# Gated sparsemax cross-attention layer followed by a capacity-limited mixture-of-experts feed-forward

A Trainium2 kernel in raw Bass, and a series of changes to it. Each change is traced through the code, then its result is given.

The kernel normalises 2048 token rows, attends from them to a 77-row context with 16 heads, and then sends the rows through routed experts of limited capacity. Attention runs in 8 chunks of 128 rows for each of two batch entries `s`: the tensor engine writes scores to `S[s]`, the scalar engine takes their positive part, and the tensor engine sums that per head into the single bank `X[s]`. The vector engine reads `X[s]`, forms a threshold step, and the tensor engine turns it through `XT[s]` and subtracts it from `S[s]`. The first pass takes 6 steps with a fitted starting guess, and a general pass of 32 steps follows if the residual is too large. All order between engines comes from counted semaphores such as `q.relu[s]`, `q.sum[s]`, `q.step[s]`, `q.stc[s]`, `q.x1[s]` and `q.res[s]`.

## The inputs

The reference program's inputs, by name, type and shape:

~~~text
x: float32 [2, 1024, 256]
ctx_1024: float32 [2, 77, 256]
g_xattn: float32 [1]
g_ffn: float32 [1]
L0_xattn_Wq: float32 [256, 256]
L0_xattn_bq: float32 [256]
L0_xattn_Wk: float32 [256, 256]
L0_xattn_bk: float32 [256]
L0_xattn_Wv: float32 [256, 256]
L0_xattn_bv: float32 [256]
L0_xattn_Wo: float32 [256, 256]
L0_xattn_bo: float32 [256]
L0_ffn_router_w: float32 [8, 256]
L0_ffn_w1: float32 [8, 256, 1024]
L0_ffn_b1: float32 [8, 1024]
L0_ffn_w2: float32 [8, 1024, 256]
L0_ffn_b2: float32 [8, 256]
~~~

## The kernel

This version passes the check below. Parts that the changes do not touch are left out, as marked.

~~~python
from contextlib import ExitStack
import numpy as np
import concourse.bass as bass
from concourse import mybir
ALU = mybir.AluOpType
ACT = mybir.ActivationFunctionType
F32 = mybir.dt.float32
BF16 = mybir.dt.bfloat16
FP16 = mybir.dt.float16
I32 = mybir.dt.int32
U32 = mybir.dt.uint32
AX_X = mybir.AxisListType.X
P = 128
B = 2
T = 1024
N = B * T
D = 256
DH = D // P
H = 16
HD = D // H
HH = H // DH
L = 77
E = 8
F = 1024
FT = F // P
CAP = -(-3 * N // (2 * E))
CT = CAP // P
NCH = N // P
CB = T // P
KT = -(-HH * L // P)
KW = KT * P
W = DH * KW
NT = DH * KT
EPS = 1e-5
PIECES = ((0, 4), (4, NT))
COARSE = 4
FINE = 2
GENERAL = 32
LIMIT = 1e-10
GUESS = (0.0497, -0.1, 0.22)
C_ID = 0
C_TRI = C_ID + P
C_ONE = C_TRI + P
C_HEAD = C_ONE + P
C_IND = C_HEAD + HH
C_IOTA = C_IND + NT * H
C_REV = C_IOTA + E
C_BASE = C_REV + E
C_ROW = C_BASE + E
C_ALL = C_ROW + 1
def constants():
    c = np.zeros((P, C_ALL), np.float32)
    neg = np.zeros((2 * H, W), np.float32)
    r = np.arange(P)
    c[:, C_ID:C_ID + P] = np.eye(P)
    c[:, C_TRI:C_TRI + P] = r[:, None] < r[None, :]
    c[:, C_ONE:C_ONE + P] = 1
    c[:, C_HEAD:C_HEAD + HH] = r[:, None] // HD == np.arange(HH)
    hk = np.arange(KW)
    head = np.where(hk < HH * L, hk // L, -1)
    sel = (np.arange(L)[:, None] == np.where(head >= 0, hk % L, -1)).astype(np.float32)
    for g in range(DH):
        hg = np.where(head >= 0, head + g * HH, -1)
        ind = hg.reshape(KT, P).T[:, :, None] == np.arange(H)
        c[:, C_IND + g * KT * H:C_IND + (g + 1) * KT * H] = ind.reshape(P, KT * H)
        neg[:, g * KW:(g + 1) * KW] = np.where(hg[None, :] == np.arange(2 * H)[:, None] % H, -1, 0)
    c[:, C_IOTA:C_IOTA + E] = np.arange(E)
    c[:, C_REV:C_REV + E] = E - np.arange(E)
    c[:, C_BASE:C_BASE + E] = np.arange(E) * CAP
    c[:, C_ROW] = E * CAP + r
    return {"cst": c, "sel": sel, "neg": neg}
class Link:
    def __init__(self, eng, sem):
        self.eng, self.sem, self.n, self.base = eng, sem, 0, 0
    def at(self, base):
        self.base, self.n = base, 0
    def __call__(self, ins):
        self.n += 1
        ins.then_inc(self.sem, 1)
        self.eng.wait_ge(self.sem, self.base + self.n)
def flamingo_layer(nc, x_d, ctx_d, gx_d, gf_d, wq_d, bq_d, wk_d, bk_d, wv_d, bv_d, wo_d, bo_d,
                   rw_d, w1_d, b1_d, w2_d, b2_d, cst_d, sel_d, neg_d, out_d):
    with ExitStack() as ctx:
        def sb(name, shape, dt=F32):
            return ctx.enter_context(nc.sbuf_tensor(name, shape, dt))
        def psum(name, shape, dt=F32):
            return ctx.enter_context(nc.psum_tensor(name, shape, dt))
        def sem(name):
            return ctx.enter_context(nc.semaphore(name))
        def sems(name, n=B):
            return [sem(f"{name}{i}") for i in range(n)]
        cst = sb("cst", [P, C_ALL])
        ident = cst[:, C_ID:C_ID + P]
        identb = sb("identb", [P, P], BF16)
        trib = sb("trib", [P, P], BF16)
        onesb = sb("onesb", [P, P], BF16)
        ones_row = cst[0:1, C_ONE:C_ONE + P]
        ind32 = cst[:, C_IND:C_IND + NT * H].rearrange("p (t h) -> p t h", t=NT)
        indb = sb("indb", [P, NT, H], BF16)
        indh = sb("indh", [P, NT, H], FP16)
        negb = sb("negb", [P, W], BF16)
        nega = sb("nega", [P, W], BF16)
        wq = sb("wq", [P, DH, D])
        wk = sb("wk", [P, DH, D])
        wv = sb("wv", [P, DH, D])
        wo = sb("wo", [P, DH, D])
        rows = sb("rows", [8, P])
        bcol = sb("bcol", [P, 4])
        bqs = sb("bqs", [P, DH])
# ... lines 110 to 125 left out
        KB = sb("KB", [P, B, W])
        VB = sb("VB", [P, B, NT, P])
        x = sb("x", [P, NCH, D])
        x1 = sb("x1", [P, NCH, D])
        stats = sb("stats", [P, NCH, 6])
        mv = sb("mv", [P, NCH, 2])
        sd = sb("sd", [P, NCH])
# ... lines 133 to 170 left out
        buf_d = nc.dram_tensor("dispatch_rows", [E * CAP + P, D], F32).ap()
        eo_d = nc.dram_tensor("expert_rows", [E * CAP, D], F32).ap()
        S = [psum(f"S{s}", [P, 3 * 512]) for s in range(B)]
        X = [psum(f"X{s}", [P, 512]) for s in range(B)]
        XT = [X[s][0:2 * H, 64:128].bitcast(BF16) for s in range(B)]
        s_cst = sem("s_cst")
        s_x = sems("s_x", 4)
        s_wk = sem("s_wk")
        s_w = sem("s_w")
# ... lines 180 to 237 left out
        class Attention:
            def __init__(self, name, steps):
                self.general, self.steps = name == "g", steps
                self.score = sems(name + "_score")
                self.relu = sems(name + "_relu")
# ... lines 243 to 245 left out
                self.stT = sems(name + "_stT")
                self.stc = sems(name + "_stc")
                self.fin = sems(name + "_fin")
                self.res = sems(name + "_res")
                self.o = sems(name + "_o")
                self.oc = sems(name + "_oc")
# ... lines 252 to 254 left out
                self.link = sem(name + "_link")
                self.SC = 2 * (steps + 1)
                self.MK = 2 * (steps - (not self.general))
                self.SM = steps + 1
            def masked(self, k):
                return self.general or k > 0
            def fine(self, k):
                return self.general or k >= COARSE
            def rows(self, k):
                return 2 * H if self.fine(k) else H
            def masks(self, k):
                return 2 * k if self.general else 2 * (k - 1)
            def loop(self, eng, body):
                if self.general:
                    with eng.Fori(0, self.steps) as k:
                        body(k)
                else:
                    for k in range(self.steps):
                        body(k)
        first = Attention("a", COARSE + FINE)
        general = Attention("g", GENERAL)
        def unless_converged(eng):
            eng.wait_ge(s_flag, 1)
            return eng.If(eng.value_load(flagi[0:1, 0:1], min_val=0, max_val=1) > 0)
# ... lines 279 to 282 left out
        def _(sp):
# ... lines 284 to 288 left out
            for k in range(4):
                sp.dma_start(x[:, 4 * k:4 * k + 4, :], x_v[:, 4 * k:4 * k + 4, :]).then_inc(s_x[k], 16)
            sp.dma_start(wq[:], halves(wq_d)).then_inc(s_w, 16)
            sp.dma_start(wo[:], halves(wo_d)).then_inc(s_w, 16)
# ... lines 293 to 297 left out
            def load_w1(e, s):
                sp.dma_start(w1[:, s], w1_d[bass.ds(e, 1)].rearrange("a (k p) f -> p (a k) f", p=P)).then_inc(s_w1[s], 16)
            def load_w2(e, s):
                sp.dma_start(w2[:, s], w2_d[bass.ds(e, 1)].rearrange("a (k p) d -> p (a k) d", p=P)).then_inc(s_w2[s], 16)
                sp.dma_start(b2b[:, s, :], b2_d[bass.ds(e, 1), :].to_broadcast([P, D])).then_inc(s_b2[s], 16)
            def load_rows(e, s):
                sp.dma_start(bufr[:, s], buf_d[bass.ds(e * CAP, CAP), :].rearrange("(c p) d -> p c d", p=P)).then_inc(s_buf[s], 16)
# ... lines 305 to 310 left out
            def store(e, s):
                sp.wait_ge(s_eoc, CT * (e + 2))
                sp.dma_start(eo_d[bass.ds(e * CAP, CAP), :].rearrange("(c p) d -> p c d", p=P), eo[:, s]).then_inc(s_eod[s], 16)
# ... lines 314 to 352 left out
        def _(act):
            for s in range(B):
                act.sem_inc(s_qc[s], 1)
                act.sem_inc(s_n2p[s], 1)
                for q in (first, general):
                    act.sem_inc(q.relu[s], q.SC)
            act.sem_inc(s_ge, FT)
# ... lines 360 to 380 left out
            def turned_input(i, s):
                act.wait_ge(s_xt[s], i + 2)
                nc.scalar.copy(xnT[:, s].rearrange("p k t -> p (k t)"), X[s][:, 0:D]).then_inc(s_xc[s], 1)
            def queries(i, s):
                act.wait_ge(s_qp[s], i + 1)
                nc.scalar.activation(qT[:, 0, bass.ds(i * P + T * s, P)], S[s][:, 0:P], ACT.Identity,
                                     bias=bqs[:, 0:1], scale=HD ** -0.5)
                nc.scalar.activation(qT[:, 1, bass.ds(i * P + T * s, P)], S[s][:, P:2 * P], ACT.Identity,
                                     bias=bqs[:, 1:2], scale=HD ** -0.5).then_inc(s_qc[s], 1)
# ... lines 390 to 397 left out
            def attend(q):
                def relu(i, s, k, out):
                    for n, (a, b) in enumerate(PIECES):
                        act.wait_ge(q.score[s], q.SC * i + 2 * k + n + 1)
                        nc.scalar.activation(out[:, s, a * P:b * P], S[s][:, a * P:b * P], ACT.Relu).then_inc(q.relu[s], 1)
                with act.Fori(0, CB) as i:
                    def step(k):
                        for s in range(B):
                            relu(i, s, k, r16)
                    q.loop(act, step)
                    for s in range(B):
                        relu(i, s, q.steps, r32)
                    for s in range(B):
                        act.wait_ge(q.o[s], i + 1)
                        nc.scalar.copy(oT[:, s].rearrange("p g t -> p (g t)"), S[s][:, 512:512 + D]).then_inc(q.oc[s], 1)
            attend(first)
            with unless_converged(act):
                attend(general)
            act.wait_ge(s_var, 2)
            nc.scalar.activation(sd[:], mv[:, :, 1], ACT.Sqrt, bias=eps[:, 0:1]).then_inc(s_sd, 1)
# ... lines 418 to 423 left out
            act.wait_ge(s_sh, 1)
            nc.scalar.activation(t3[:].rearrange("p c e -> p (c e)"), t3[:].rearrange("p c e -> p (c e)"), ACT.Exp).then_inc(s_ex, 1)
            with act.Fori(0, E) as e:
                for f in range(FT):
                    act.wait_ge(s_h, FT * e + f + 1)
                    nc.scalar.activation(hT[:, f, :], S[0][:, (f % 2) * 512:(f % 2) * 512 + CAP], ACT.Gelu,
                                         bias=b1T[:, bass.ds(FT * e + f, 1)]).then_inc(s_ge, 1)
        @block.vector
        def _(dve):
            for s in range(B):
                dve.sem_inc(s_lgc[s], 1)
                for q in (first, general):
                    dve.sem_inc(q.x1[s], 1)
                    dve.sem_inc(q.res[s], 1)
            dve.sem_inc(s_btc, DH)
            dve.sem_inc(s_eoc, CT)
            link = Link(dve, s_vl)
            nc.vector.memset(eps[:], EPS)
            nc.vector.memset(off[:], 0.0)
            nc.vector.memset(nega[:], 0.0)
            nc.vector.memset(negb[:], 0.0)
            link(nc.vector.memset(partsT[:], 0.0))
            dve.wait_ge(s_cst, 16)
            nc.vector.tensor_copy(identb[:], ident)
            nc.vector.tensor_copy(trib[:], cst[:, C_TRI:C_TRI + P])
            nc.vector.tensor_copy(onesb[:], cst[:, C_ONE:C_ONE + P])
            nc.vector.tensor_copy(indb[:], ind32)
            link(nc.vector.tensor_copy(indh[:], ind32))
            def norm_scales():
                for c in range(NCH):
                    ins = nc.vector.bn_aggr(mv[:, c, :], stats[:, c, :])
                ins.then_inc(s_var, 1)
            for k in range(4):
                dve.wait_ge(s_x[k], 16)
                for c in range(4 * k, 4 * k + 4):
                    ins = nc.vector.bn_stats(stats[:, c, :], x[:, c, :])
            link(ins)
            norm_scales()
            dve.wait_ge(s_smT, 1)
            nc.vector.tensor_copy(bcol[:], X[0][:, 0:4])
            nc.vector.tensor_copy(rwT[:].rearrange("p k e -> p (k e)"), X[0][:, 8:8 + DH * E])
            link(nc.vector.tensor_copy(b1T[:], X[0][:, 64:64 + E * FT]))
            nc.vector.tensor_scalar(bqs[:], bcol[:, 0:DH], HD ** -0.5, None, ALU.mult).then_inc(s_smc, 1)
            dve.wait_ge(s_kp, 1)
            for n in range(B * DH):
                b, g = divmod(n, DH)
                ins = nc.vector.tensor_scalar(kT[:, b, g, :], S[0][:, n * P:n * P + L], bcol[:, DH + g:DH + g + 1], None,
                                              ALU.add, ALU.add, accum_out=ksum[:, n:n + 1])
            link(ins)
            link(nc.vector.tensor_scalar(ksum[:], ksum[:], 1.0 / L, None, ALU.mult))
            for n in range(B * DH):
                b, g = divmod(n, DH)
                ins = nc.vector.tensor_scalar(kT[:, b, g, :], kT[:, b, g, :], ksum[:, n:n + 1], None, ALU.subtract)
            ins.then_inc(s_kc, 1)
            dve.wait_ge(s_kc, 1)
            dve.wait_ge(s_kb, 1)
            for n in range(B * DH):
                b, g = divmod(n, DH)
                nc.vector.tensor_tensor(KB[:, b, g * KW:g * KW + HH * L].rearrange("p (h l) -> p h l", h=HH),
                                        kT[:, b, g, :].unsqueeze(1).to_broadcast([P, HH, L]),
                                        cst[:, C_HEAD:C_HEAD + HH].unsqueeze(2).to_broadcast([P, HH, L]), ALU.mult)
            for g in range(DH):
                dve.wait_ge(s_sp, g + 1)
                for b in range(B):
                    ins = nc.vector.tensor_tensor(
                        VB[:, b, g * KT:(g + 1) * KT, :].rearrange("p t (h d) -> p t h d", d=HD),
                        S[g][:, 0:KT * D].rearrange("p (t b h d) -> p t b h d", b=B, d=HD, h=HH)[:, :, b],
                        ind32[:, g * KT:(g + 1) * KT, g * HH:(g + 1) * HH].unsqueeze(3).to_broadcast([P, KT, HH, HD]), ALU.mult)
            ins.then_inc(s_vc, 1)
            dve.wait_ge(s_tg, 1)
            nc.vector.tensor_scalar(bob[:], bob[:], tg[:, 0:1], None, ALU.mult).then_inc(s_bob, 1)
            dve.wait_ge(s_neg, 16)
            nc.vector.tensor_copy(negb[0:2 * H, :], neg32[:])
            link(nc.vector.tensor_copy(nega[0:H, :], neg32[0:H, :]))
            dve.wait_ge(s_sd, 1)
            link(nc.vector.reciprocal(rs[:], sd[:]))
            with dve.Fori(0, CB) as i:
                for s in range(B):
                    c = i + CB * s
                    dve.wait_ge(s_xt[s], i + 1)
                    nc.vector.tensor_scalar(xn[:, s:s + 1, :], x[:, bass.ds(c, 1), :], mv[:, bass.ds(c, 1), 0:1].squeeze(2),
                                            rs[:, bass.ds(c, 1)], ALU.subtract, ALU.mult).then_inc(s_xn[s], 1)
            def attend(q):
                link = Link(dve, q.link)
                fine_links, coarse_links, guess_links, end_links = 3, 2, 1, 2
                per_chunk = B * (end_links + (q.steps * fine_links if q.general else
                                              guess_links + (COARSE - 1) * coarse_links + FINE * fine_links))
                def mask(i, s, k, n):
                    if not q.masked(k):
                        return
                    cols = slice(PIECES[n][0] * P, PIECES[n][1] * P)
                    dve.wait_ge(q.relu[s], q.SC * (i + 1) + 2 * k + n + 1)
                    ins = nc.vector.tensor_scalar(msk[:, s, cols], r16[:, s, cols], 0.0, None, ALU.is_gt)
                    if q.fine(k):
                        ins = nc.vector.scalar_tensor_tensor(rlo[:, s, cols], S[s][:, cols], 0.0, r16[:, s, cols],
                                                             ALU.max, ALU.subtract)
                    ins.then_inc(q.mask[s], 1)
                def newton(i, s, k, before):
                    link.at(per_chunk * i + before)
                    dve.wait_ge(q.sum[s], q.SM * i + k + 1)
                    total, count = X[s][:, 0:H], X[s][:, H:2 * H]
                    if not q.masked(k):
                        link(nc.vector.tensor_scalar(step[:, s, :], total, GUESS[0], GUESS[1], ALU.mult, ALU.add))
                        nc.vector.tensor_scalar(parts[:, s, 0:H], step[:, s, :], GUESS[2], None, ALU.min).then_inc(q.step[s], 1)
                    else:
                        link(nc.vector.tensor_scalar(cnt[:, s, :], count, 1.0, None, ALU.max))
                        link(nc.vector.reciprocal(cnt[:, s, :], cnt[:, s, :]))
                        if not q.fine(k):
                            nc.vector.scalar_tensor_tensor(parts[:, s, 0:H], total, -1.0, cnt[:, s, :],
                                                           ALU.add, ALU.mult).then_inc(q.step[s], 1)
                        else:
                            nc.vector.scalar_tensor_tensor(parts[:, s, 0:H], total, -1.0, cnt[:, s, :], ALU.add, ALU.mult)
                            link(nc.vector.scalar_tensor_tensor(step[:, s, :], total, -1.0, cnt[:, s, :], ALU.add, ALU.mult))
                            nc.vector.tensor_tensor(parts[:, s, H:2 * H], step[:, s, :], parts[:, s, 0:H],
                                                    ALU.subtract).then_inc(q.step[s], 1)
                    return link.n
                def turned(i, s, k):
                    dve.wait_ge(q.stT[s], q.steps * i + k + 1)
                    nc.vector.tensor_copy(partsT[0:q.rows(k), s, :], XT[s][0:q.rows(k), :]).then_inc(q.stc[s], 1)
                with dve.Fori(0, CB) as i:
                    if q.general:
                        with dve.Fori(0, q.steps) as k:
                            for s in range(B):
                                mask(i, s, k, 0)
                                mask(i, s, k, 1)
                                assert newton(i, s, k, B * fine_links * k + fine_links * s) == fine_links
                                turned(i, s, k)
                        before = B * fine_links * q.steps
                    else:
                        before = 0
                        for k in range(q.steps):
                            for s in range(B):
                                mask(i, s, k, 1)
                                before += newton(i, s, k, before)
                                if (s, k) != (B - 1, q.steps - 1):
                                    mask(i, 1 - s, k + s, 0)
                                turned(i, s, k)
                    link.at(per_chunk * i + before)
                    for s in range(B):
# ... lines 563 to 567 left out
                    for s in range(B):
                        c = i + CB * s
                        dve.wait_ge(q.y[s], i + 1)
                        if not q.general:
                            dve.wait_ge(s_xb, B * i + s + 1)
                        nc.vector.scalar_tensor_tensor(x1[:, bass.ds(c, 1), :], S[s][:, 1024:1024 + D].unsqueeze(1), tg[:, 0:1],
                                                       x[:, bass.ds(c, 1), :], ALU.mult, ALU.add).then_inc(q.x1[s], 1)
                    for s in range(B):
                        dve.wait_ge(q.sum[s], q.SM * (i + 1))
                        nc.vector.tensor_scalar(step[:, s, :], X[s][:, 0:H], -1.0, None, ALU.add).then_inc(q.res[s], 1)
                    for s in range(B):
                        c = i + CB * s
                        dve.wait_ge(q.x1[s], i + 2)
                        nc.vector.bn_stats(stats[:, bass.ds(c, 1), :].squeeze(1), x1[:, bass.ds(c, 1), :].squeeze(1)).then_inc(q.st, 1)
                    for s in range(B):
                        dve.wait_ge(q.res[s], i + 2)
                        link(nc.vector.tensor_tensor(rest[:, s, :], step[:, s, :], step[:, s, :], ALU.mult))
                        link(nc.vector.tensor_tensor(off[:, s, :], off[:, s, :], rest[:, s, :], ALU.max))
                    assert q.general or link.n + before == per_chunk
                dve.wait_ge(q.st, NCH)
            dve.wait_ge(s_zero, 32)
# ... lines 589 to 593 left out
            with unless_converged(dve):
                attend(general)
            norm_scales()
            dve.wait_ge(s_sd, 2)
            link(nc.vector.reciprocal(rs[:], sd[:]))
            def norm(i, s):
                c = i + CB * s
                dve.wait_ge(s_n2t[s], i + 1)
                dve.wait_ge(s_n2p[s], i + 1)
                nc.vector.tensor_scalar(xn[:, s:s + 1, :], x1[:, bass.ds(c, 1), :], mv[:, bass.ds(c, 1), 0:1].squeeze(2),
                                        rs[:, bass.ds(c, 1)], ALU.subtract, ALU.mult).then_inc(s_n2[s], 1)
            def logits(i, s):
                dve.wait_ge(s_lgp[s], i + 1)
                nc.vector.tensor_copy(lg[:, bass.ds(i + CB * s, 1), :], S[s][:, 0:E].unsqueeze(1)).then_inc(s_lgc[s], 1)
# ... lines 608 to 660 left out
        def _(pe):
            mm = nc.tensor.matmul
            def acc(out, lhsT, rhs, first):
                return mm(out, lhsT, rhs, start=first, stop=True, skip_group_check=True)
            for s in range(B):
                pe.sem_inc(s_xt[s], 1)
                pe.sem_inc(s_n2t[s], 1)
            pe.wait_ge(s_cst, 16)
            pe.wait_ge(s_ctx, 16)
            for b in range(B):
                for k in range(DH):
                    n = b * DH + k
                    last = nc.tensor.transpose(X[1][:, n * L:(n + 1) * L], cx[:, b, k * P:(k + 1) * P], ident[0:L, 0:L])
            last.then_inc(s_cxT, 1)
            pe.wait_ge(s_small, 16 * 8)
            nc.tensor.transpose(X[0][:, 0:4], rows[0:4, :], ident[0:4, 0:4])
            for k in range(DH):
                nc.tensor.transpose(X[0][:, 8 + k * E:8 + (k + 1) * E], rw[:, k * P:(k + 1) * P], ident[0:E, 0:E])
            nc.tensor.transpose(X[0][:, 64:64 + E * FT], b1r[:], ident[0:E * FT, 0:E * FT]).then_inc(s_smT, 1)
            pe.wait_ge(s_cxc, 1)
            pe.wait_ge(s_wk, 16)
            for n in range(B * DH):
                b, g = divmod(n, DH)
                for k in range(DH):
                    last = mm(S[0][:, n * P:n * P + L], wk[:, k, g * P:(g + 1) * P], cxT[:, b, k, :], start=k == 0, stop=k == DH - 1)
            last.then_inc(s_kp, 1)
            pe.wait_ge(s_w, 48)
            for b in range(B):
                out = S[1][0:L, b * D:(b + 1) * D]
                for k in range(DH):
                    mm(out, cxT[:, b, k, :], wv[:, k, :], start=k == 0, stop=False)
                last = mm(out, ones_row[:, 0:L], bvr[:], start=False, stop=True)
            last.then_inc(s_vp, 1)
            pe.wait_ge(s_kc, 1)
            pe.wait_ge(s_vs, 1)
            pe.wait_ge(s_sel, 16)
            for g in range(DH):
                for t in range(KT):
                    last = mm(S[g][:, t * D:(t + 1) * D].rearrange("p (b c) -> p b c", b=B), sel[:, t * P:(t + 1) * P],
                              vs[:, :, g * P:(g + 1) * P], start=True, stop=True)
                last.then_inc(s_sp, 1)
            pe.wait_ge(s_smc, 1)
            pe.wait_ge(s_vc, 1)
            def turn_input(i, s):
                pe.wait_ge(s_xn[s], i + 1)
                for k in range(DH):
                    last = nc.tensor.transpose(X[s][:, k * P:(k + 1) * P], xn[:, s, k * P:(k + 1) * P], ident)
                last.then_inc(s_xt[s], 1)
            def queries(i, s):
                pe.wait_ge(s_xc[s], i + 1)
                pe.wait_ge(s_qc[s], i + 1)
                for g in range(DH):
                    for k in range(DH):
                        last = mm(S[s][:, g * P:(g + 1) * P], wq[:, k, g * P:(g + 1) * P], xnT[:, s, k, :],
                                  start=k == 0, stop=k == DH - 1)
                last.then_inc(s_qp[s], 1)
            for s in range(B):
                turn_input(0, s)
            with pe.Fori(0, CB - 1) as i:
                for s in range(B):
                    queries(i, s)
                    turn_input(i + 1, s)
            for s in range(B):
                queries(CB - 1, s)
            for s in range(B):
                pe.wait_ge(s_qc[s], CB + 1)
            def attend(q):
                def scores(i, s):
                    pe.wait_ge(q.relu[s], q.SC * (i + 1))
                    pe.wait_ge(q.x1[s], i + 1)
                    pe.wait_ge(q.res[s], i + 1)
                    for a, b in PIECES:
                        for t in range(a, b):
                            last = acc(S[s][:, t * P:(t + 1) * P], KB[:, s, t * P:(t + 1) * P],
                                       qT[:, t // KT, bass.ds(i * P + T * s, P)], t % 4 == 0)
                        last.then_inc(q.score[s], 1)
                def add(out, s, part, ind, n, first=False):
                    for t in range(*PIECES[n]):
                        last = acc(out, part[:, s, t * P:(t + 1) * P], ind[:, t, :], first and t == 0)
                    return last
                def sums(i, s, k):
                    for n in range(2):
                        pe.wait_ge(q.relu[s], q.SC * (i + 1) + 2 * k + n + 1)
                        last = add(X[s][:, 0:H], s, r16, indb, n, n == 0)
                        if q.masked(k):
                            pe.wait_ge(q.mask[s], q.MK * i + q.masks(k) + n + 1)
                            last = add(X[s][:, H:2 * H], s, msk, indb, n)
                        if q.fine(k):
                            last = add(X[s][:, 0:H], s, rlo, indh, n)
                    last.then_inc(q.sum[s], 1)
                def result_sums(i, s):
                    pe.wait_ge(q.fin[s], 2 * i + 2)
                    for n in range(2):
                        add(X[s][:, 0:H], s, r16, indb, n, n == 0)
                        last = add(X[s][:, 0:H], s, rlo, indh, n)
                    last.then_inc(q.sum[s], 1)
                def turn(i, s, k):
                    pe.wait_ge(q.step[s], q.steps * i + k + 1)
                    nc.tensor.transpose(XT[s][0:q.rows(k), :], parts[:, s, 0:q.rows(k)], identb[:]).then_inc(q.stT[s], 1)
                def move(i, s, k):
                    neg = negb if q.fine(k) else nega
                    pe.wait_ge(q.stc[s], q.steps * i + k + 1)
                    for a, b in PIECES:
                        for t in range(a, b):
                            last = acc(S[s][:, t * P:(t + 1) * P], neg[:, t * P:(t + 1) * P], partsT[:, s, :], False)
                        last.then_inc(q.score[s], 1)
                def keep_warm(s, n):
                    for _ in range(n):
                        mm(X[s][:, 128:512], identb[:], negb[:, 0:512 - 128], start=True, stop=True)
                with pe.Fori(0, CB) as i:
                    for s in range(B):
                        scores(i, s)
                    def step(k):
                        sums(i, 0, k)
                        keep_warm(1, 2)
                        turn(i, 0, k)
                        sums(i, 1, k)
                        move(i, 0, k)
                        keep_warm(0, 2)
                        turn(i, 1, k)
                        move(i, 1, k)
                    q.loop(pe, step)
                    for s in range(B):
                        pe.wait_ge(q.relu[s], q.SC * (i + 2))
                        for t in range(NT):
                            g = t // KT
                            last = acc(S[s][:, 512 + g * P:512 + (g + 1) * P], VB[:, s, t, :], r32[:, s, t * P:(t + 1) * P], t == 0)
                        last.then_inc(q.o[s], 1)
                    for s in range(B):
                        result_sums(i, s)
                    for s in range(B):
                        pe.wait_ge(q.oc[s], i + 1)
                        for g in range(DH):
                            last = mm(S[s][:, 1024:1024 + D], oT[:, s, g, :], wo[:, g, :], start=g == 0, stop=g == DH - 1)
                        last.then_inc(q.y[s], 1)
                for s in range(B):
                    pe.wait_ge(q.x1[s], CB + 1)
                    pe.wait_ge(q.res[s], CB + 1)
            attend(first)
            pe.wait_ge(s_flp, 1)
            mm(X[0][:, 0:1], cst[:, C_ONE:C_ONE + P], flag[:, 1:2], start=True, stop=True).then_inc(s_fls, 1)
            with unless_converged(pe):
                attend(general)
            def turn_normed(i, s):
                pe.wait_ge(s_n2[s], i + 1)
                for k in range(DH):
                    last = nc.tensor.transpose(X[s][:, k * P:(k + 1) * P], xn[:, s, k * P:(k + 1) * P], ident)
                last.then_inc(s_n2t[s], 1)
            def logits(i, s):
                pe.wait_ge(s_n2c[s], i + 1)
                pe.wait_ge(s_lgc[s], i + 1)
                for k in range(DH):
                    last = mm(S[s][:, 0:E], xnT[:, s, k, :], rwT[:, k, :], start=k == 0, stop=k == DH - 1)
                last.then_inc(s_lgp[s], 1)
            for s in range(B):
                turn_normed(0, s)
            with pe.Fori(0, CB - 1) as i:
                for s in range(B):
                    logits(i, s)
                    turn_normed(i + 1, s)
            for s in range(B):
                logits(CB - 1, s)
            pe.wait_ge(s_ohb, 1)
            for s in range(B):
                pe.wait_ge(s_lgc[s], CB + 1)
            acc(X[0][:, 0:NCH * E], trib[:], ohb[:].rearrange("p c e -> p (c e)"), True)
            for c in range(1, NCH):
                last = acc(X[0][:, c * E:NCH * E].rearrange("p (c e) -> p c e", e=E), onesb[:],
                           ohb[:, c - 1:c, :].to_broadcast([P, NCH - c, E]), False)
            last.then_inc(s_pos, 1)
            pe.wait_ge(s_idx, 1)
            def turn_rows(i, s):
                pe.wait_ge(s_buf[s], 16 * i + 16)
                pe.wait_ge(s_btc, DH * (2 * i + s + 1))
                for k in range(DH):
                    for t in range(CT):
                        last = nc.tensor.transpose(X[k][:, t * P:(t + 1) * P], bufr[:, s, t, k * P:(k + 1) * P], ident)
                last.then_inc(s_bt, 1)
            def up(i, s, f):
                e = 2 * i + s
                if f == 0:
                    pe.wait_ge(s_w1[s], 16 * i + 16)
                    pe.wait_ge(s_btc, DH * (e + 2))
                if f >= 2:
                    pe.wait_ge(s_ge, FT * (e + 1) + f - 1)
                else:
                    pe.wait_ge(s_ge, FT * (e + 1))
                for k in range(DH):
                    last = mm(S[0][:, (f % 2) * 512:(f % 2) * 512 + CAP], w1[:, s, k, f * P:(f + 1) * P], bufT[:, s, k, :],
                              start=k == 0, stop=k == DH - 1)
                last.then_inc(s_h, 1)
            def down(i, s, f):
                e = 2 * i + s
                if f == 0:
                    pe.wait_ge(s_w2[s], 16 * i + 16)
                    pe.wait_ge(s_eoc, CT * (e + 1))
                pe.wait_ge(s_ge, FT * (e + 1) + f + 1)
                for t in range(CT):
                    last = mm(S[1][:, 512 * t:512 * t + D], hT[:, f, t * P:(t + 1) * P], w2[:, s, f, :],
                              start=f == 0, stop=f == FT - 1)
                    if f == FT - 1:
                        last.then_inc(s_eo, 1)
            def expert(i, s, more):
                up(i, s, 0)
                for f in range(1, FT):
                    up(i, s, f)
                    down(i, s, f - 1)
                if more:
                    turn_rows(i + s, 1 - s)
                down(i, s, FT - 1)
            turn_rows(0, 0)
            with pe.Fori(0, E // 2 - 1) as i:
                for s in range(2):
                    expert(i, s, True)
            expert(E // 2 - 1, 0, True)
            expert(E // 2 - 1, 1, False)
_INPUTS = {
# ... lines 878 to 882 left out
def kernel(**inputs):
# ... lines 884 to 894 left out
    for name, a in arrays.items():
        args.append(nc.dram_tensor(name, a.shape, mybir.dt.from_np(a.dtype), kind="ExternalInput").ap())
    args.append(nc.dram_tensor("out_dram", (N, D), F32, kind="ExternalOutput").ap())
# ... lines 898 to 901 left out
~~~

## The check

Each version is built for the chip and then run in the instruction-level simulator with its race detector on. The run must end, and the outputs must be finite and agree with the reference within bounds. A version can fail by a data race (a PSUM bank conflict among them), a semaphore race, a deadlock, NaN or inf, wrong values, a read of memory that it has not written, or a refusal by the build. The simulator fills memory that was never written with NaN and refuses most reads of bytes that still belong to an earlier tile.

## Change 1, to the kernel above

~~~diff
--- before.py
+++ after.py
@@ -739,6 +739,8 @@
                         last = acc(out, part[:, s, t * P:(t + 1) * P], ind[:, t, :], first and t == 0)
                     return last
                 def sums(i, s, k):
+                    if q.general or k == 0:
+                        pe.wait_ge(q.res[s], i + 1)
                     for n in range(2):
                         pe.wait_ge(q.relu[s], q.SC * (i + 1) + 2 * k + n + 1)
                         last = add(X[s][:, 0:H], s, r16, indb, n, n == 0)
@@ -766,7 +768,7 @@
                         last.then_inc(q.score[s], 1)
                 def keep_warm(s, n):
                     for _ in range(n):
-                        mm(X[s][:, 128:512], identb[:], negb[:, 0:512 - 128], start=True, stop=True)
+                        mm(X[s][:, 256:512], identb[:], negb[:, 0:512 - 256], start=True, stop=True)
                 with pe.Fori(0, CB) as i:
                     for s in range(B):
                         scores(i, s)
~~~

This change makes `sums` wait on `q.res[s]` in every general step and at step 0 of the first pass, and narrows the `keep_warm` matmuls to `X[s][:, 256:512]` with a matching slice of `negb`. Two things are to be checked: whether `q.res[s]` can always reach `i + 1` before `sums` blocks on it, and whether each `keep_warm` falls outside any open accumulation group in `X[s]`.

`q.res[s]` starts at 1 through `dve.sem_inc(q.res[s], 1)` and gains 1 per chunk from the vector read of `X[s][:, 0:H]` after `result_sums`. `scores(i, s)` still holds `pe.wait_ge(q.res[s], i + 1)` and stands on the same queue before every `sums` of chunk `i`. The count never falls within a pass, so the new wait asks for a value already reached and cannot block.

`X[s]` is one bank, and the Trainium skill ("PSUM — Partial Sum Buffer") says a starting matmul clears the written-bits of the whole bank. In the chunk loop each accumulating group in `X[s]` opens and closes inside one call of `sums` or `result_sums`. `keep_warm(1, 2)` stands after `sums(i, 0, k)` and `keep_warm(0, 2)` after `move(i, 0, k)`, so both fall between groups. Columns 256 to 511 miss the sums (0 to 31) and `XT[s]` (64 to 127).

Vector reads have ended as well: the preceding `turn` and `move` on that bank waited on `q.step[s]` and `q.stc[s]`. At step 0, `scores(i, 1)` has waited on `q.res[1]`.

Verdict: it passes the check.

Result: the version passed the check.

## Change 2, on top of change 1

This one passes the check and is taken as given; some later changes start from it.

~~~diff
--- before.py
+++ after.py
@@ -768,7 +768,7 @@
                         last.then_inc(q.score[s], 1)
                 def keep_warm(s, n):
                     for _ in range(n):
-                        mm(X[s][:, 256:512], identb[:], negb[:, 0:512 - 256], start=True, stop=True)
+                        mm(X[s][:, 128:512], identb[:], negb[:, 0:512 - 128], start=True, stop=True)
                 with pe.Fori(0, CB) as i:
                     for s in range(B):
                         scores(i, s)
@@ -778,7 +778,7 @@
                         turn(i, 0, k)
                         sums(i, 1, k)
                         move(i, 0, k)
-                        keep_warm(0, 2)
+                        keep_warm(0, 1)
                         turn(i, 1, k)
                         move(i, 1, k)
                     q.loop(pe, step)
~~~

## Change 3, on top of change 2

~~~diff
--- before.py
+++ after.py
@@ -37,6 +37,7 @@
 FINE = 2
 GENERAL = 32
 LIMIT = 1e-10
+FILL = (2, 0)
 GUESS = (0.0497, -0.1, 0.22)
 C_ID = 0
 C_TRI = C_ID + P
@@ -490,6 +491,12 @@
                         S[g][:, 0:KT * D].rearrange("p (t b h d) -> p t b h d", b=B, d=HD, h=HH)[:, :, b],
                         ind32[:, g * KT:(g + 1) * KT, g * HH:(g + 1) * HH].unsqueeze(3).to_broadcast([P, KT, HH, HD]), ALU.mult)
             ins.then_inc(s_vc, 1)
+            for k in range(4):
+                dve.wait_ge(s_x[k], 16)
+                for c in range(4 * k, 4 * k + 4):
+                    ins = nc.vector.bn_stats(stats[:, c, :], x[:, c, :])
+            link(ins)
+            norm_scales()
             dve.wait_ge(s_tg, 1)
             nc.vector.tensor_scalar(bob[:], bob[:], tg[:, 0:1], None, ALU.mult).then_inc(s_bob, 1)
             dve.wait_ge(s_neg, 16)
@@ -728,7 +735,6 @@
                 def scores(i, s):
                     pe.wait_ge(q.relu[s], q.SC * (i + 1))
                     pe.wait_ge(q.x1[s], i + 1)
-                    pe.wait_ge(q.res[s], i + 1)
                     for a, b in PIECES:
                         for t in range(a, b):
                             last = acc(S[s][:, t * P:(t + 1) * P], KB[:, s, t * P:(t + 1) * P],
@@ -760,25 +766,22 @@
                     pe.wait_ge(q.step[s], q.steps * i + k + 1)
                     nc.tensor.transpose(XT[s][0:q.rows(k), :], parts[:, s, 0:q.rows(k)], identb[:]).then_inc(q.stT[s], 1)
                 def move(i, s, k):
+                    pe.wait_ge(q.stc[s], q.steps * i + k + 1)
                     neg = negb if q.fine(k) else nega
-                    pe.wait_ge(q.stc[s], q.steps * i + k + 1)
                     for a, b in PIECES:
                         for t in range(a, b):
                             last = acc(S[s][:, t * P:(t + 1) * P], neg[:, t * P:(t + 1) * P], partsT[:, s, :], False)
                         last.then_inc(q.score[s], 1)
-                def keep_warm(s, n):
-                    for _ in range(n):
-                        mm(X[s][:, 128:512], identb[:], negb[:, 0:512 - 128], start=True, stop=True)
+                    for _ in range(FILL[s]):
+                        mm(X[s][:, 128:512], identb[:], negb[:, 0:384], start=True, stop=True)
                 with pe.Fori(0, CB) as i:
                     for s in range(B):
                         scores(i, s)
                     def step(k):
                         sums(i, 0, k)
-                        keep_warm(1, 2)
                         turn(i, 0, k)
                         sums(i, 1, k)
                         move(i, 0, k)
-                        keep_warm(0, 1)
                         turn(i, 1, k)
                         move(i, 1, k)
                     q.loop(pe, step)
~~~

This change repeats the `bn_stats` loop and `norm_scales()` after `s_vc`, drops the `q.res[s]` wait from `scores`, and replaces `keep_warm` with `FILL[s]` matmuls at the end of `move`. Two things are to be checked: whether each wait on `s_var` still stands for the write of `mv` its reader needs, and whether `X[s]` is untouched between `result_sums` and the `q.res[s]` wait in `sums`.

`norm_scales()` writes all 16 rows of `mv` and adds 1 to `s_var`; it is now called three times. `sd` is the square root of `mv[:, :, 1]` plus `eps`, and the vector engine learns that `mv` has been read from `s_sd`: `dve.wait_ge(s_sd, 1)` for the first norm, `dve.wait_ge(s_sd, 2)` for the second. The new call stands in front of `dve.wait_ge(s_sd, 1)`, and the vector waits ahead of it name `s_cst`, `s_x`, `s_smT`, `s_kp`, `s_kc`, `s_kb`, `s_sp` and the vector engine's own `s_vl`. The early call lets the first square root start on `mv`, and the repeated `bn_aggr` rewrites `mv` without waiting for it. That is a race.

With `x` unchanged the rewritten values equal the old ones, so this overlap breaks the simulator's rule only. A second fault, met after the chunk loops, does harm: the new call already satisfies `act.wait_ge(s_var, 2)`, so the later square root can read `mv` before the last `norm_scales()`.

At the other place `scores` writes only `S[s]`, `FILL[1]` is 0, and the fills on `X[0]` follow `sums(i, 0, k)`. `X[s]` stays untouched until the `q.res[s]` wait.

Verdict: it fails with a data race.

Result: the version failed with a data race.

~~~text
RaceCondition: Single-core race (core 0)
WRITE(mv) without proper synchronization with prior op READ(mv) which is Activation instruction #16, but this WRITE is only synchronized with Activation instructions through #15.
Prior Instruction I-330 : ACT Activation wait:S[s_var]>=1 out=[dt.float32@sd_set:[[16, 128], [1, 16]]] in=[dt.float32@mv_set+1:[[32, 128], [2, 16]], dt.float32@eps_set:[[1, 128], [1, 1]], 1, 0] func=ActivationFunctionType.Sqrt  update:S[s_sd]++1
Current Instruction I-776 : DVE BNStatsAggregate wait:S[s_vl]>=7 out=[dt.float32@mv_set:[[32, 128], [1, 2]]] in=[dt.float32@stats_set:[[96, 128], [1, 6]]] 
Prior Instruction Traceback:
  File 
~~~

## Change 4, on top of change 2

~~~diff
--- before.py
+++ after.py
@@ -728,7 +728,6 @@
                 def scores(i, s):
                     pe.wait_ge(q.relu[s], q.SC * (i + 1))
                     pe.wait_ge(q.x1[s], i + 1)
-                    pe.wait_ge(q.res[s], i + 1)
                     for a, b in PIECES:
                         for t in range(a, b):
                             last = acc(S[s][:, t * P:(t + 1) * P], KB[:, s, t * P:(t + 1) * P],
@@ -760,8 +759,8 @@
                     pe.wait_ge(q.step[s], q.steps * i + k + 1)
                     nc.tensor.transpose(XT[s][0:q.rows(k), :], parts[:, s, 0:q.rows(k)], identb[:]).then_inc(q.stT[s], 1)
                 def move(i, s, k):
+                    pe.wait_ge(q.stc[s], q.steps * i + k + 1)
                     neg = negb if q.fine(k) else nega
-                    pe.wait_ge(q.stc[s], q.steps * i + k + 1)
                     for a, b in PIECES:
                         for t in range(a, b):
                             last = acc(S[s][:, t * P:(t + 1) * P], neg[:, t * P:(t + 1) * P], partsT[:, s, :], False)
@@ -774,11 +773,11 @@
                         scores(i, s)
                     def step(k):
                         sums(i, 0, k)
-                        keep_warm(1, 2)
+                        keep_warm(1, 0)
                         turn(i, 0, k)
                         sums(i, 1, k)
                         move(i, 0, k)
-                        keep_warm(0, 1)
+                        keep_warm(0, 0)
                         turn(i, 1, k)
                         move(i, 1, k)
                     q.loop(pe, step)
~~~

This change drops the `q.res[s]` wait from `scores`, sets both `keep_warm` counts to zero, and moves the `neg` selection below the `q.stc[s]` wait in `move`. Two things are to be checked: whether the wait in `sums` precedes the next chunk's first write to `X[s]`, and whether `scores` can run before `q.res[s]` without disturbing data still being read from `S[s]`.

`for _ in range(n)` with `n` at 0 emits nothing, so in the chunk loop only `sums`, `turn` and `result_sums` write `X[s]`. After `result_sums(i - 1, s)` the tensor engine issues the output matmuls and `scores`, all into `S[s]`. The first write to `X[0]` is then `sums(i, 0, 0)`. The first to `X[1]` is `sums(i, 1, 0)`, since the `sums` and `turn` before it touch only `X[0]`. Each stands behind `pe.wait_ge(q.res[s], i + 1)`, which both passes emit at step 0. Later steps follow a `move` that waited on `q.stc[s]`.

`scores` overwrites columns 0 to 1279 of `S[s]`. The scalar reads in `relu` are awaited by `pe.wait_ge(q.relu[s], q.SC * (i + 1))`, the copy to `oT` by `q.oc[s]` before the output matmuls, the reads in `mask` by `q.mask[s]` in `sums`, and the read of `S[s][:, 1024:1024 + D]` by the kept `q.x1[s]` wait. The read that raises `q.res[s]` takes `X[s]` and writes `step`, so `scores` cannot disturb it. The moved `neg` selection is a Python assignment and emits no instruction.

Verdict: it passes the check.

Result: the version passed the check.

## Change 5, on top of change 1

~~~diff
--- before.py
+++ after.py
@@ -728,7 +728,6 @@
                 def scores(i, s):
                     pe.wait_ge(q.relu[s], q.SC * (i + 1))
                     pe.wait_ge(q.x1[s], i + 1)
-                    pe.wait_ge(q.res[s], i + 1)
                     for a, b in PIECES:
                         for t in range(a, b):
                             last = acc(S[s][:, t * P:(t + 1) * P], KB[:, s, t * P:(t + 1) * P],
~~~

This change removes the `q.res[s]` wait from `scores`, leaving the conditional one in `sums`. Two things are to be checked: whether `keep_warm(1, 2)` in a chunk's first step is ordered after the vector engine's result read of `X[1]`, and whether the wait in `sums` orders that read of `X[s][:, 0:H]` before the next chunk's first write there.

At a chunk's end the vector engine issues the `x1` reads for `s` = 0 and 1, then the result read of `X[0]` raising `q.res[0]`, then that of `X[1]` raising `q.res[1]`. Entering chunk 1, `scores` now waits only on `q.relu[s]` and `q.x1[s]`, and the `q.x1[s]` increments come before both result reads. `sums(1, 0, 0)` waits for `q.res[0]` to reach 2. Next on the tensor queue is `keep_warm(1, 2)`, which has no wait; the one on `q.res[1]` comes later, in `sums(1, 1, 0)`.

With `q.res[0]` at 2 and `q.res[1]` still at 1, the tensor engine can write `X[1][:, 256:512]` while the vector engine reads `X[1][:, 0:H]`. Both lie in one 2 KiB bank, and the Trainium skill ("PSUM — Partial Sum Buffer") rules out two engines on one bank and quadrant at once, even at disjoint columns.

The wait in `sums` does order each result read before the next write to columns 0 to 15. For `X[1]` it stands behind the unordered write, so the bank collides.

Verdict: it fails with a data race.

Result: the version failed with a data race.

~~~text
PsumBankConflict: PSUM bank conflict (core 0): PE WRITE(X1) and the earlier DVE READ(X1) both use PSUM bank 7, partitions 0-31, and nothing orders them: the earlier instruction is DVE instruction #173 and engine PE is only synchronized with DVE instructions through #172. Two engines may not access one 2048-byte PSUM bank within the same 32-partition quadrant at the same time, reads included and whether or not their bytes overlap (here partitions 0-127 on DVE and 0-127 on PE): the bank is one single-ported RAM per partition and the hardware does not arbitrate. On trn2 the NEFF runs to completion and NRT reports TRAINIUM_NC_ERROR_TYPE_PSUM_COLLISION (NRT_EXEC_COMPLETED_WITH_ERR, code 1004), a colliding read can return corrupted data and a colliding Activation or DVE write is mostly dropped; measured for every pairing of a PE write, an Activation read or write and a DVE read or write in one block, clean across quadrants and across banks. Order the two with a semaphore wait, or put them on different banks. (neuron-cc's scheduler fences such pairs, in a pass concourse does not run; Tile serializes the accesses to each PSUM bank.)
[cut]
~~~

## Change 6, to the kernel above

~~~diff
--- before.py
+++ after.py
@@ -728,7 +728,6 @@
                 def scores(i, s):
                     pe.wait_ge(q.relu[s], q.SC * (i + 1))
                     pe.wait_ge(q.x1[s], i + 1)
-                    pe.wait_ge(q.res[s], i + 1)
                     for a, b in PIECES:
                         for t in range(a, b):
                             last = acc(S[s][:, t * P:(t + 1) * P], KB[:, s, t * P:(t + 1) * P],
~~~

This change removes the `q.res[s]` wait from `scores`, the only wait on that semaphore inside the tensor engine's chunk loop. Two things are to be checked: whether some remaining wait orders the vector engine's result read of `X[s][:, 0:H]` before the next chunk's `sums` writes there, and whether that read of `X[1]` ends before `keep_warm(1, 2)` writes the bank.

The vector engine ends chunk 0 with the `x1` reads of `S[0]` and `S[1]`, and only then reads `X[0][:, 0:H]` and `X[1][:, 0:H]`, raising `q.res[0]` and `q.res[1]`. In chunk 1 the tensor engine waits in `scores` for `q.relu[s]` at 28, `q.SC` being 14, and for `q.x1[s]` at 2. Both `q.x1` counts are reached before the result reads. `sums(1, 0, 0)` then waits for `q.relu[0]` at 29, which the scalar engine raises from the new scores alone; at step 0 of the first pass there is no mask wait. So its starting matmul can write `X[0][:, 0:H]` while the vector engine still reads those columns. No remaining wait orders the pair, and the bank rule of the Trainium skill ("PSUM — Partial Sum Buffer") is broken as well.

`keep_warm(1, 2)` has no wait of its own either, so its write to `X[1]` can meet the vector engine's result read of that bank. This second fault comes after `sums(1, 0, 0)` on the tensor queue, so the collision on `X[0]` is met first.

Verdict: it fails with a data race.

Result: the version failed with a data race.

~~~text
PsumBankConflict: PSUM bank conflict (core 0): PE WRITE(X0) and the earlier DVE READ(X0) both use PSUM bank 6, partitions 0-31, and nothing orders them: the earlier instruction is DVE instruction #172 and engine PE is only synchronized with DVE instructions through #171. Two engines may not access one 2048-byte PSUM bank within the same 32-partition quadrant at the same time, reads included and whether or not their bytes overlap (here partitions 0-127 on DVE and 0-127 on PE): the bank is one single-ported RAM per partition and the hardware does not arbitrate. On trn2 the NEFF runs to completion and NRT reports TRAINIUM_NC_ERROR_TYPE_PSUM_COLLISION (NRT_EXEC_COMPLETED_WITH_ERR, code 1004), a colliding read can return corrupted data and a colliding Activation or DVE write is mostly dropped; measured for every pairing of a PE write, an Activation read or write and a DVE read or write in one block, clean across quadrants and across banks. Order the two with a semaphore wait, or put them on different banks. (neuron-cc's scheduler fences such pairs, in a pass concourse does not run; Tile serializes the accesses to each PSUM bank.)
[cut]
~~~
